# A change to a kernel

A Trainium2 kernel in Tile for eight cores. Each change is traced through the code before it is run; then its result is given, and at the end why.

## The inputs

From the reference program:

~~~python
kernel_name = 'mk_decoder_preln_d1_seqx_r4_385c3f'
~~~

The reference program's inputs, by name, type and shape, before any split over the cores:

~~~text
x: bfloat16 [8, 256, 512]
ctx_2048: bfloat16 [8, 256, 512]
L0_attn_Wq: bfloat16 [512, 512]
L0_attn_bq: bfloat16 [512]
L0_attn_Wk: bfloat16 [512, 512]
L0_attn_bk: bfloat16 [512]
L0_attn_Wv: bfloat16 [512, 512]
L0_attn_bv: bfloat16 [512]
L0_attn_Wo: bfloat16 [512, 512]
L0_attn_bo: bfloat16 [512]
L0_xattn_ssm_kernel: bfloat16 [32, 512]
L0_xattn_D: bfloat16 [32]
L0_ffn_w_router: bfloat16 [8, 512]
L0_ffn_w1: bfloat16 [8, 352, 512]
L0_ffn_w2: bfloat16 [8, 512, 352]
L0_ffn_w3: bfloat16 [8, 352, 512]
~~~

## The kernel

This version passes the check below.

~~~python
import math
import ml_dtypes
import numpy as np
import concourse.bass as bass
from concourse import mybir
from concourse.kernels.custom_comms.mesh import tile_mesh_allgather_device
from concourse.libnrt import ArmIdentity, PhysicalAddress, get_dma_mask_from_physical
BF = mybir.dt.bfloat16
F32 = mybir.dt.float32
ALU = mybir.AluOpType
ACT = mybir.ActivationFunctionType
AX = mybir.AxisListType
H, D, E = 16, 32, 512
NX, FE = 8, 352
CAP = 64
OFF = [0, 8, 15, 21, 26, 30, 33, 35, 36]
def input_shard_spec():
    batch = (("core_a", "core_b", "hbm"), None, None)
    return {"x": batch, "ctx_2048": batch}
def _slopes():
    start = 2 ** (-(2 ** -(math.log2(H) - 3)))
    return [start * start**i for i in range(H)]
def _aug_rows():
    bf = ml_dtypes.bfloat16
    a = np.zeros((128, 4, 2, 128), np.float32)
    sl = np.asarray(_slopes(), np.float32)
    for g in range(4):
        for c in range(4):
            a[32 * g + c, c] = 1.0
            a[32 * g + 4 + c, c] = 1.0
            rest = (sl[4 * c + g] * np.arange(256, dtype=np.float32)).reshape(2, 128)
            for r in range(3):
                term = rest.astype(bf).astype(np.float32)
                a[32 * g + 8 + r, c] = term
                rest = rest - term
    return a.astype(bf)
def kernel(tc, ins, outs):
    nc = tc.nc
    out = outs[0]
    slopes = _slopes()
    from contextlib import ExitStack
    with ExitStack() as es:
        cst = es.enter_context(tc.tile_pool(name="cst", bufs=1))
        wts = es.enter_context(tc.tile_pool(name="wts", bufs=1))
        big = es.enter_context(tc.tile_pool(name="big", bufs=1))
        wk = es.enter_context(tc.tile_pool(name="wk", bufs=2))
        sm = es.enter_context(tc.tile_pool(name="sm", bufs=4))
        dr = es.enter_context(tc.tile_pool(name="dr", bufs=1, space=bass.MemoryType.DRAM))
        pp = es.enter_context(tc.tile_pool(name="pp", bufs=7, space=bass.MemoryType.PSUM))
        es.enter_context(tc.manual_schedule())
        def ps(shape=(128, 512), dt=F32, tag="ps"):
            return pp.tile(list(shape), dt, tag=tag, name=tag, bufs={"ps": 6, "acc": 2}[tag])
        xin = big.tile([128, 2, E], BF, name="xin", tag="xin")
        nc.sync.dma_start(out=xin[:, 0, :], in_=ins["x"][0, 0:128, :])
        nc.scalar.dma_start(out=xin[:, 1, :], in_=ins["x"][0, 128:256, :])
        wqkvo = {}
        def load_w(n):
            w = wts.tile([128, 4, E], BF, name=n, tag=n)
            nc.sync.dma_start_transpose(out=w[:], in_=ins["L0_attn_" + n][:, :])
            wqkvo[n] = w
        kern = big.tile([32, 640], BF, name="kern")
        dcol = big.tile([32, 1], BF, name="dcol")
        brow = cst.tile([1, 2, E], BF, name="brow")
        bqk8 = cst.tile([8, 128], BF, name="bqk8")
        wrow = cst.tile([8, E], BF, name="wrow")
        aug_d = nc.inline_tensor(_aug_rows(), name="aug_rows")
        aug = cst.tile([128, 4, 2, 128], BF, name="aug")
        load_w("Wq")
        for i, n in enumerate(("bq", "bk")):
            nc.scalar.dma_start(out=bqk8[4 * i : 4 * i + 4, :], in_=ins["L0_attn_" + n][:].rearrange("(c p) -> c p", p=128))
        nc.scalar.dma_start(out=kern[:, 128:640], in_=ins["L0_xattn_ssm_kernel"][:, :])
        nc.scalar.dma_start(out=dcol[:], in_=ins["L0_xattn_D"][:].rearrange("(h o) -> h o", o=1))
        load_w("Wk")
        ctxT = big.tile([128, 4, 256], BF, name="ctxT")
        nc.sync.dma_start_transpose(out=ctxT[:], in_=ins["ctx_2048"][0])
        load_w("Wv")
        for i, n in enumerate(("bv", "bo")):
            nc.sync.dma_start(out=brow[0:1, i, :], in_=ins["L0_attn_" + n][:].rearrange("(o e) -> o e", o=1))
        nc.sync.dma_start(out=aug[:], in_=aug_d[:, :, :, :])
        nc.sync.dma_start(out=wrow[:], in_=ins["L0_ffn_w_router"][:, :])
        dist = cst.tile([128, 384], F32, name="dist")
        nc.gpsimd.iota(dist[:, 0:128], pattern=[[1, 128]], base=0, channel_multiplier=0,
                       allow_small_or_imprecise_dtypes=True)
        nc.gpsimd.iota(dist[:, 128:384], pattern=[[1, 256]], base=0, channel_multiplier=0,
                       allow_small_or_imprecise_dtypes=True)
        nc.gpsimd.affine_select(out=dist[:, 0:128], in_=dist[:, 0:128], pattern=[[-1, 128]], compare_op=ALU.is_ge,
                                fill=-1e30, base=0, channel_multiplier=1)
        nc.gpsimd.affine_select(out=dist[:, 128:384], in_=dist[:, 128:384], pattern=[[-1, 256]], compare_op=ALU.is_ge,
                                fill=-1e30, base=128, channel_multiplier=1)
        ident = cst.tile([128, 128], BF, name="ident")
        nc.gpsimd.memset(ident[:], 1.0)
        nc.gpsimd.affine_select(out=ident[:], in_=ident[:], pattern=[[-1, 128]], compare_op=ALU.is_equal,
                                fill=0.0, base=0, channel_multiplier=1)
        flip = cst.tile([128, 128], BF, name="flip")
        nc.gpsimd.memset(flip[:], 1.0)
        nc.gpsimd.affine_select(out=flip[:], in_=flip[:], pattern=[[1, 128]], compare_op=ALU.is_equal,
                                fill=0.0, base=-127, channel_multiplier=1)
        cmask = cst.tile([128, 1, 128], BF, name="cmask")
        nc.gpsimd.memset(cmask[:], 0.0)
        before = cst.tile([128, 128], BF, name="before")
        slots = cst.tile([128, NX, CAP], BF, name="slots")
        onec = cst.tile([128, 128], BF, name="onec")
        zeros = cst.tile([128, 512], BF, name="zeros")
        nc.vector.memset(zeros[:], 0.0)
        mhalf = cst.tile([128, 1], F32, name="mhalf")
        nc.vector.memset(mhalf[:], -0.5)
        ones = cst.tile([1, 128], BF, name="ones")
        nc.vector.memset(ones[:], 1.0)
        mm = big.tile([128, 2, 4, 32], BF, name="mm")
        nc.vector.memset(mm[:], 0.0)
        nc.vector.memset(mm[:, :, :, 8:11], 1.0)
        nc.vector.memset(kern[:, 0:128], 0.0)
        bias = big.tile([128, H, 384], F32, name="bias", tag="bias")
        def bias_rows(h0, h1):
            for h in range(h0, h1):
                nc.vector.tensor_scalar(bias[:, h, :], dist[:], float(slopes[h]), None, ALU.mult)
        acc_live = []
        def fill(n):
            p = ps(tag="acc" if not acc_live else "ps")
            for _ in range(n):
                nc.tensor.matmul(p[:], lhsT=zeros[:, 0:128], rhs=zeros[:], start=True, stop=True)
        class LN:
            def __init__(self, src, name, dst=None):
                self.src = src
                self.st = sm.tile([128, 6], F32, name="st", tag="st")
                self.mv = sm.tile([128, 2], F32, name="mv", tag="mv")
                self.ve = sm.tile([128, 1], F32, name="ve", tag="ve")
                self.rs = sm.tile([128, 1], F32, name="rs", tag="rs")
                self.y = wk.tile([128, E], BF, name=name, tag="lnout", bufs=2)[:] if dst is None else dst
            def stats(self):
                nc.vector.bn_stats(self.st[:], self.src)
                nc.vector.bn_aggr(self.mv[:], self.st[:])
                nc.vector.tensor_scalar(self.ve[:], self.mv[:, 1:2], 1e-5, None, ALU.add)
                nc.gpsimd.tensor_tensor(self.rs[:], self.ve[:], mhalf[:], ALU.pow)
                return self
            def apply(self):
                nc.vector.tensor_scalar(self.y, self.src, self.mv[:, 0:1], self.rs[:], ALU.subtract, ALU.mult)
                return self
            def transposed(self, dst):
                p = ps((128, 4, 128), BF)
                for c in range(4):
                    nc.tensor.transpose(p[:, c, :], self.y[:, c * 128 : (c + 1) * 128], ident[:])
                nc.scalar.copy(dst, p[:])
        xnT = big.tile([128, 4, 256], BF, name="xnT", tag="xnT")
        bias_rows(0, 4)
        fill(9)
        l0 = LN(xin[:, 0, :], "xn")
        l1 = LN(xin[:, 1, :], "xn")
        l0.stats()
        l1.stats()
        l0.apply()
        l1.apply()
        nc.gpsimd.affine_select(out=cmask[:, 0, :], in_=cmask[:, 0, :], pattern=[[1, 128]], compare_op=ALU.is_ge,
                                fill=-1e30, base=0, channel_multiplier=-1)
        va = big.tile([128, 2, H, 33], BF, name="va")
        nc.gpsimd.memset(va[:, :, :, 32:33], 1.0)
        nc.gpsimd.memset(before[:], 1.0)
        nc.gpsimd.affine_select(out=before[:], in_=before[:], pattern=[[1, 128]], compare_op=ALU.is_gt,
                                fill=0.0, base=0, channel_multiplier=-1)
        nc.gpsimd.iota(slots[:], pattern=[[0, NX], [1, CAP]], base=-128, channel_multiplier=0,
                       allow_small_or_imprecise_dtypes=True)
        nc.gpsimd.memset(onec[:], 1.0)
        permute = cst.tile([128, 128], BF, name="permute")
        nc.gpsimd.tensor_copy(permute[:].rearrange("p (j h) -> p j h", j=8), ident[:].rearrange("p (h j) -> p j h", j=8))
        l0.transposed(xnT[:, :, 0:128])
        l1.transposed(xnT[:, :, 128:256])
        scale = 1.0 / math.sqrt(D)
        bqkT = cst.tile([128, 8], F32, name="bqkT")
        p = ps((128, 8), BF)
        nc.tensor.transpose(p[:], bqk8[:], ident[0:8, 0:8])
        nc.vector.tensor_scalar(bqkT[:, 0:4], p[:, 0:4], scale, None, ALU.mult)
        nc.vector.tensor_copy(bqkT[:, 4:8], p[:, 4:8])
        nc.vector.tensor_add(kern[:, 128:129], kern[:, 128:129], dcol[:])
        kscr = dr.tile([32, 640], BF, name="kscr")
        nc.sync.dma_start(out=kscr[:, :], in_=kern[:])
        load_w("Wo")
        toep = big.tile([128, 16, 576], BF, name="toep", tag="toep")
        for p0 in (0, 8):
            for a in range(2):
                src = kscr[2 * p0 + a : 2 * p0 + a + 1, 1:513]
                src = bass.AP(tensor=src.tensor, offset=src.offset, ap=[[1, 64], [1280, 8], [1, 576]])
                nc.sync.dma_start(out=toep[64 * a : 64 * a + 64, p0 : p0 + 8, :], in_=src)
        wq, wkk, wv, wo = (wqkvo[n] for n in ("Wq", "Wk", "Wv", "Wo"))
        w13, w2c, w2pad = {}, {}, []
        def load_w13(e0):
            if e0 == 6:
                v = big.tile([128, 2, 4, 2 * FE], BF, name="w13_6")[:]
            else:
                v = wts.tile([128, 2, 4, 2 * FE], BF, name=f"w13_{e0}")[:]
            for a, n in enumerate(("L0_ffn_w1", "L0_ffn_w3")):
                nc.sync.dma_start_transpose(out=v[:, a], in_=ins[n][e0 : e0 + 2].rearrange("e f h -> (e f) h"))
            for e in (e0, e0 + 1):
                w13[e] = [v[:, a, :, (e - e0) * FE : (e - e0 + 1) * FE] for a in range(2)]
        def load_w2(e0, n):
            v = wts.tile([128, 3, n, E], BF, name=f"w2_{e0}")[:]
            rows = ins["L0_ffn_w2"][e0 : e0 + n].rearrange("e h f -> (e h) f")
            flat = v.rearrange("p a e f -> p a (e f)")
            nc.sync.dma_start_transpose(out=flat[:, 0:2], in_=rows[:, 0:256])
            nc.sync.dma_start_transpose(out=flat[:, 2:3], in_=rows[:, 224:352])
            for e in range(e0, e0 + n):
                w2c[e] = v[:, :, e - e0, :]
        def zero_pad(e0, n):
            for e in range(e0, e0 + n):
                nc.gpsimd.memset(w2c[e][0:32, 2, :], 0.0)
        load_w13(0)
        load_w2(0, 4)
        load_w13(2)
        load_w13(4)
        load_w2(4, 2)
        bias_rows(4, 16)
        qT = big.tile([128, 4, 256], BF, name="qT")
        kT = big.tile([128, 4, 256], BF, name="kT")
        def project(w, c2):
            p = ps((128, 2, 256))
            for cc in range(2):
                c = 2 * c2 + cc
                for k in range(4):
                    nc.tensor.matmul(p[:, cc, :], lhsT=w[:, k, c * 128 : (c + 1) * 128], rhs=xnT[:, k, :],
                                     start=(k == 0), stop=(k == 3), skip_group_check=True)
            return p
        kT2 = big.tile([128, 8, 8, 16], BF, name="kT2", tag="kT2")
        kv = big.tile([128, 8, 36, 16], BF, name="kv")
        y = big.tile([128, 4, 36, 32], BF, name="y")
        def flips():
            src = ctxT[:].rearrange("p l (h a i) -> p l h a i", a=2, i=8)
            for half in range(2):
                p = ps((128, 4, 16, 8))
                for a in range(2):
                    nc.tensor.matmul(p[64 * a : 64 * a + 64], lhsT=flip[:, 64 - 64 * half : 128 - 64 * half],
                                     rhs=src[:, :, :, a, :], start=True, stop=True, skip_group_check=True)
                for l in range(4):
                    nc.scalar.copy(kT2[:, 2 * l + half].rearrange("p i h -> p h i"), p[:, l])
        for c2 in range(2):
            p = project(wq, c2)
            for cc in range(2):
                c = 2 * c2 + cc
                nc.scalar.activation(qT[:, c, :], p[:, cc, :], ACT.Identity, bias=bqkT[:, c : c + 1], scale=scale)
        for c2 in range(2):
            p = project(wkk, c2)
            nc.vector.tensor_tensor(kT[:, 2 * c2 : 2 * c2 + 2, :], p[:],
                                    bqkT[:, 4 + 2 * c2 : 6 + 2 * c2].rearrange("p (c o) -> p c o", o=1)
                                    .to_broadcast([128, 2, 256]), ALU.add)
            if c2 == 0:
                flips()
        mneg = big.tile([128, 2, 4, 4], F32, name="mneg")
        mT = big.tile([128, 256], BF, name="mT")
        PT = big.tile([128, 3, 4, 4, 128], BF, name="PT", tag="PT")
        rm = {}
        def rm_mm(t, c0, g0):
            nk = 128 * (t + 1)
            cs = 4 // (t + 1)
            tiles = {g: ps((128, cs, nk)) for g in (g0, g0 + 1)}
            for cc in range(cs):
                for g in tiles:
                    r = slice(32 * g, 32 * g + 32)
                    nc.tensor.matmul(tiles[g][:, cc, :], lhsT=qT[r, c0 + cc, t * 128 : t * 128 + 128],
                                     rhs=kT[r, c0 + cc, 0:nk], start=True, stop=True, skip_group_check=True)
            rm[t, c0, g0] = tiles
        def rm_dve(t, c0, g0):
            nk = 128 * (t + 1)
            cs = 4 // (t + 1)
            for g, tile_ in rm.pop((t, c0, g0)).items():
                for cc in range(cs):
                    c = c0 + cc
                    h = 4 * c + g
                    junk = wk.tile([128, 256], BF, name="junk")
                    nc.vector.tensor_tensor_reduce(
                        out=junk[:, 0:nk], in0=tile_[:, cc, :],
                        in1=bias[:, h, 0:128] if t == 0 else bias[:, h, 128:384],
                        scale=-1.0, scalar=3.0e38, op0=ALU.add, op1=ALU.min,
                        accum_out=mneg[:, t, g, c : c + 1])
        def max_split(t):
            nc.vector.tensor_copy(mm[:, t, :, 0:4], mneg[:, t])
            nc.vector.tensor_tensor(mm[:, t, :, 4:8], mneg[:, t], mm[:, t, :, 0:4], ALU.subtract)
        def max_rows(t):
            p = ps((128, 128), BF)
            nc.tensor.transpose(p[:], mm[:, t].rearrange("p g r -> p (g r)"), ident[:])
            nc.scalar.copy(mT[:, t * 128 : t * 128 + 128], p[:])
        sc = {}
        def scores(t, kt, g0):
            qs = slice(t * 128, t * 128 + 128)
            tiles = {g: ps((128, 4, 128)) for g in (g0, g0 + 1)}
            if kt == t:
                for g in tiles:
                    nc.tensor.matmul(tiles[g][:], lhsT=ident[:], rhs=cmask[:].to_broadcast([128, 4, 128]),
                                     start=True, stop=False, skip_group_check=True)
            for c in range(4):
                for g in tiles:
                    r = slice(32 * g, 32 * g + 32)
                    nc.tensor.matmul(tiles[g][:, c, :], lhsT=kT[r, c, kt * 128 : kt * 128 + 128],
                                     rhs=qT[r, c, qs], start=(kt != t and c == 0), stop=False, skip_group_check=True)
            sc[t, kt, g0] = tiles
        def expo_mm(t, kt, g0):
            qs = slice(t * 128, t * 128 + 128)
            tiles = sc[t, kt, g0]
            for c in range(4):
                for g in tiles:
                    r = slice(32 * g, 32 * g + 32)
                    nc.tensor.matmul(tiles[g][:, c, :], lhsT=aug[r, c, kt, :],
                                     rhs=mT[r, qs], start=False, stop=True, skip_group_check=True)
        def expo_act(t, kt, g):
            nc.scalar.activation(PT[:, t + kt, g], sc[t, kt, g & 2][g][:], ACT.Exp)
        def expo(t, kt, g0):
            expo_mm(t, kt, g0)
            expo_act(t, kt, g0)
            expo_act(t, kt, g0 + 1)
            sc.pop((t, kt, g0))
        def v_proj(t):
            p = ps(tag="acc" if t == 0 else "ps")
            nc.tensor.matmul(p[:], lhsT=ones[:], rhs=brow[0:1, 0, :], start=True, stop=False)
            for k in range(4):
                nc.tensor.matmul(p[:], lhsT=xnT[:, k, t * 128 : (t + 1) * 128], rhs=wv[:, k, :],
                                 start=False, stop=(k == 3))
            nc.scalar.copy(va[:, t, :, 0:32], p[:].rearrange("p (h d) -> p h d", d=32))
        pv, oo = {}, {}
        def pv_mm(t):
            for hb in range(2):
                p = pv[t, hb] = ps((128, 8, 33))
                for hh in range(8):
                    h = 8 * hb + hh
                    c, g = h // 4, h % 4
                    for kt in range(t + 1):
                        nc.tensor.matmul(p[:, hh, :], lhsT=PT[:, t + kt, g, c, :], rhs=va[:, kt, h, :],
                                         start=(kt == 0), stop=(kt == t), skip_group_check=True)
        def pv_norm(t):
            o = oo[t] = wk.tile([128, E], BF, name="o")
            for hb in range(2):
                p = pv.pop((t, hb))
                rc = sm.tile([128, 8, 1], F32, name="rc", tag="rc")
                nc.vector.reciprocal(rc[:], p[:, :, 32:33])
                nc.vector.tensor_tensor(o[:, hb * 256 : (hb + 1) * 256].rearrange("p (h d) -> p h d", d=32),
                                        p[:, :, 0:32], rc[:].to_broadcast([128, 8, 32]), ALU.mult)
        def attn_tr(t):
            o = oo.pop(t)
            pT = ps((128, 4, 128), BF)
            for c in range(4):
                nc.tensor.transpose(pT[:, c, :], o[:, c * 128 : (c + 1) * 128], ident[:])
            oT = oo[t] = wk.tile([128, 4, 128], BF, name="oT")
            nc.scalar.copy(oT[:].rearrange("p c (j h) -> p c h j", j=8), pT[:].rearrange("p c (h j) -> p c h j", j=8))
        acc = {}
        def attn_pre(t):
            acc[t] = ps(tag="acc")
            nc.tensor.matmul(acc[t][:], lhsT=permute[:], rhs=xin[:, t, :], start=True, stop=False, skip_group_check=True)
            nc.tensor.matmul(acc[t][:], lhsT=ones[:], rhs=brow[0:1, 1, :], start=False, stop=False,
                             skip_group_check=True)
        def attn_wo(t):
            oT = oo.pop(t)
            for c in range(4):
                nc.tensor.matmul(acc[t][:], lhsT=oT[:, c, :], rhs=wo[:, c, :], start=False, stop=(c == 3),
                                 skip_group_check=True)
        def pairs(engine, i):
            n = 8 - i
            engine.tensor_tensor(kv[:, :, OFF[i] : OFF[i + 1], :], kT2[:, :, i:8, :],
                                 kT2[:, :, i : i + 1, :].to_broadcast([128, 8, n, 16]), ALU.mult)
        def conv(p0, n):
            tiles = [ps((128, 3, 4, 36)) for _ in range(2)]
            for hh in range(n):
                for d in range(-1, 7):
                    ob0 = (d + 1) // 2
                    for a in range(2):
                        r = slice(64 * a, 64 * a + 64)
                        nc.tensor.matmul(
                            tiles[a][:, hh, ob0:4, :],
                            lhsT=toep[r, p0 + hh, (d + 1) * 64 : (d + 1) * 64 + 128],
                            rhs=kv[r, 2 * ob0 - d : 7 - d : 2, :, p0 + hh],
                            start=(d == -1),
                            stop=(d == 6),
                            skip_group_check=True,
                        )
            for a in range(2):
                dst = y[:].rearrange("p l r (h a) -> p a h l r", a=2)[:, a, p0 : p0 + n]
                nc.scalar.copy(dst, tiles[a][:, 0:n])
        xn3T = big.tile([128, 4, 256], BF, name="xn3T", tag="xnT")
        wrt = cst.tile([128, 4, NX], BF, name="wrt")
        q2s = {}
        def router_weights():
            p = ps((128, 4, NX), BF)
            for c in range(4):
                nc.tensor.transpose(p[:, c, :], wrow[:, c * 128 : (c + 1) * 128], ident[0:8, 0:8])
            nc.scalar.copy(wrt[:], p[:])
        def q_t(ln, t):
            q2 = q2s[t] = wk.tile([128, 4, 8, 16], BF, name="q2")
            ln.transposed(q2[:].rearrange("p l i h -> p l (i h)"))
        def gate(t, i):
            P, q2 = Pb[:, t], q2s[t]
            hs = slice(16 * t, 16 * t + 16)
            n = 8 - i
            nc.vector.tensor_tensor(P[:, :, i, i:8, :], y[:, :, OFF[i] : OFF[i + 1], hs],
                                    q2[:, :, i : i + 1, :].to_broadcast([128, 4, n, 16]), ALU.mult)
            if i < 7:
                nc.vector.tensor_tensor(P[:, :, i + 1 : 8, i, :], y[:, :, OFF[i] + 1 : OFF[i + 1], hs],
                                        q2[:, :, i + 1 : 8, :], ALU.mult)
        def gate_sum(t, r):
            for l in range(4):
                nc.tensor.matmul(acc[t][:, l * 128 : (l + 1) * 128], lhsT=Pb[:, t, l, r].rearrange("p j h -> p (j h)"),
                                 rhs=ident[:], start=False, stop=(r == 7), skip_group_check=True)
        xn3 = big.tile([128, 2, E], BF, name="xn3")
        posm = big.tile([128, 2, NX, 1], BF, name="posm")
        cw = big.tile([128, 2, NX, 1], BF, name="cw")
        sel = big.tile([128, 2, NX], BF, name="sel")
        lg = big.tile([128, 2, NX], F32, name="lg")
        m8 = big.tile([128, 2, 8], F32, name="m8")
        count = big.tile([128, 1], F32, name="count")
        counts8 = big.tile([128, 8, 1], F32, name="counts8")
        counti = big.tile([128, 1], mybir.dt.int32, name="counti")
        def choose(t):
            pl = ps((128, NX))
            for c in range(4):
                nc.tensor.matmul(pl[:], lhsT=xn3T[:, c, t * 128 : t * 128 + 128], rhs=wrt[:, c, :],
                                 start=(c == 0), stop=(c == 3))
            nc.vector.max(m8[:, t], pl[:])
            nc.vector.tensor_scalar(sel[:, t], pl[:], m8[:, t, 1:2], None, ALU.is_ge)
            nc.vector.tensor_copy(lg[:, t], pl[:])
        def rank(t):
            p = ps((128, NX))
            nc.tensor.matmul(p[:], lhsT=before[:], rhs=sel[:, t], start=True, stop=True)
            nc.vector.scalar_tensor_tensor(posm[:, t, :, 0], sel[:, t], -128.0, p[:], ALU.mult, ALU.add)
        def one_hot(t, base):
            d = wk.tile([128, NX, CAP], BF, name="d")
            key = posm[:, t]
            if base:
                key = sm.tile([128, NX, 1], BF, name="key", tag="key")
                nc.vector.tensor_scalar(key[:], posm[:, t], float(-base), None, ALU.add)
                key = key[:]
            nc.vector.tensor_tensor(d[:], slots[:], key.to_broadcast([128, NX, CAP]), ALU.is_equal)
            return d
        def mix(t):
            df = sm.tile([128, 1], F32, name="df", tag="df")
            nc.vector.tensor_tensor(df[:], m8[:, t, 0:1], m8[:, t, 1:2], ALU.subtract)
            th = sm.tile([128, 1], F32, name="th", tag="th")
            nc.scalar.activation(th[:], df[:], ACT.Tanh, scale=0.5)
            return th
        def mix_rows(t, th):
            eq = sm.tile([128, NX], F32, name="eq", tag="eq")
            nc.vector.tensor_scalar(eq[:], lg[:, t], m8[:, t, 0:1], None, ALU.is_ge)
            wlo = sm.tile([128, 1], F32, name="wlo", tag="wlo")
            nc.vector.tensor_scalar(wlo[:], th[:], -0.5, 0.5, ALU.mult, ALU.add)
            mk = sm.tile([128, NX], F32, name="mk", tag="mk")
            nc.vector.tensor_scalar(mk[:], sel[:, t], wlo[:], None, ALU.mult)
            nc.vector.scalar_tensor_tensor(cw[:, t, :, 0], eq[:], th[:], mk[:], ALU.mult, ALU.add)
        def gather(t, d, tag):
            xg = wts.tile([128, 4, NX, CAP], BF, name="xg", tag=tag)
            for c in range(4):
                p = ps((128, NX, CAP))
                nc.tensor.matmul(p[:], lhsT=xn3[:, t, c * 128 : (c + 1) * 128], rhs=d[:], start=True, stop=True)
                (nc.vector.tensor_copy if c % 2 and t else nc.scalar.copy)(xg[:, c], p[:])
            return xg
        def back_dve(t, d):
            dw = wk.tile([128, NX, CAP], BF, name="dw")
            nc.vector.tensor_tensor(dw[:], d[:], cw[:, t].to_broadcast([128, NX, CAP]), ALU.mult)
            return dw
        def back_pe(dw):
            p = ps((128, 4, 128), BF)
            for q in range(4):
                nc.tensor.transpose(p[:, q, :], dw[:, 2 * q : 2 * q + 2, :].rearrange("p e s -> p (e s)"), ident[:])
            wt = wk.tile([128, 4, 128], BF, name="wt")
            nc.scalar.copy(wt[:], p[:])
            return wt
        fin = big.tile([128, 2, E], BF, name="fin", tag="xin")
        def gates_mm(xg, q):
            hh = []
            for a in range(2):
                p = ps((128, FE))
                for k in range(4):
                    for e in range(2):
                        nc.tensor.matmul(p[CAP * e : CAP * e + CAP], lhsT=xg[:, k, 2 * q + e, :],
                                         rhs=w13[2 * q + e][a][:, k, :],
                                         start=(k == 0), stop=(k == 3), skip_group_check=True)
                hh.append(p)
            s = wk.tile([128, FE], BF, name="s")
            nc.scalar.activation(s[:], hh[0][:], ACT.Silu)
            return s, hh[1]
        def gates_dve(sh):
            gw = wk.tile([128, FE], BF, name="gw")
            nc.vector.tensor_tensor(gw[:], sh[0][:], sh[1][:], ALU.mult)
            return gw
        def hidden_t(gw):
            p = ps((128, 3, 128), BF)
            for j, f0 in enumerate((0, 128, 224)):
                nc.tensor.transpose(p[:, j, :], gw[:, f0 : f0 + 128], ident[:])
            gT = wk.tile([128, 3, 128], BF, name="gT", bufs=3)
            nc.scalar.copy(gT[:], p[:])
            return gT
        yb_of = []
        def down(t, q, gw):
            p = ps()
            for j in range(3):
                for e in range(2):
                    nc.tensor.matmul(p[CAP * e : CAP * e + CAP], lhsT=gw[:, j, CAP * e : CAP * e + CAP], rhs=w2c[2 * q + e][:, j, :],
                                     start=(j == 0), stop=(j == 2), skip_group_check=True)
            nc.scalar.copy(yb_of[0][:, t, q, :], p[:])
        def combine(t, wt):
            for q in range(4):
                nc.tensor.matmul(acc[t][:], lhsT=wt[:, q, :], rhs=yb_of[0][:, t, q, :],
                                 start=False, stop=(q == 3), skip_group_check=True)
        def finish(t):
            nc.scalar.copy(fin[:, t, :], acc[t][:])
        def max_count():
            p = ps((128, 2, NX))
            for t in range(2):
                nc.tensor.matmul(p[:, t, :], lhsT=onec[:], rhs=sel[:, t], start=True, stop=True, skip_group_check=True)
            nc.vector.reduce_max(count[:], p[:].rearrange("p t e -> p (t e)"), axis=AX.X)
            with tc.collective(replica_groups=[list(range(8))], shared_outs=[counts8[:]], sems=1) as cc:
                cc.remote_dma_broadcast_einops(counts8[:], count[:], remote_sem=cc.sems[0],
                                               repeat="R p f -> S p R f")
                cc.wait_inc(cc.sems[0], 16, acquire=[counts8[:]])
        def chip_count():
            nc.vector.reduce_max(counti[:], counts8[:].rearrange("p r o -> p (r o)"), axis=AX.X)
        load_w13(6)
        load_w2(6, 2)
        rm_mm(0, 0, 0)
        rm_mm(0, 0, 2)
        rm_dve(0, 0, 0)
        rm_dve(0, 0, 2)
        max_split(0)
        for i in range(1, 8):
            pairs(nc.gpsimd, i)
        v_proj(0)
        rm_mm(1, 0, 0)
        rm_dve(1, 0, 0)
        scores(0, 0, 0)
        acc_live.append(1)
        fill(3)
        max_rows(0)
        fill(1)
        expo(0, 0, 0)
        rm_mm(1, 0, 2)
        rm_dve(1, 0, 2)
        scores(0, 0, 2)
        expo(0, 0, 2)
        rm_mm(1, 2, 0)
        rm_dve(1, 2, 0)
        fill(2)
        attn_pre(0)
        v_proj(1)
        pairs(nc.vector, 0)
        pv_mm(0)
        pv_norm(0)
        rm_mm(1, 2, 2)
        rm_dve(1, 2, 2)
        max_split(1)
        Pb = big.tile([128, 2, 4, 8, 8, 16], BF, name="P", tag="bias")
        conv(0, 2)
        attn_tr(0)
        conv(2, 3)
        max_rows(1)
        attn_wo(0)
        a0 = LN(acc[0][:], "qn").stats()
        conv(5, 3)
        scores(1, 1, 0)
        expo_mm(1, 1, 0)
        attn_pre(1)
        a0.apply()
        expo_act(1, 1, 0)
        q_t(a0, 0)
        expo_act(1, 1, 1)
        sc.pop((1, 1, 0))
        scores(1, 1, 2)
        expo(1, 1, 2)
        for i in range(8):
            gate(0, i)
        scores(1, 0, 0)
        expo(1, 0, 0)
        for r in range(3):
            gate_sum(0, r)
        scores(1, 0, 2)
        expo(1, 0, 2)
        pre = cst.tile([1, 1], BF, name="pre")
        nc.scalar.activation(pre[:], PT[0:1, 1, 3, 3, 127:128], ACT.Silu)
        for r in range(3, 8):
            gate_sum(0, r)
        b0 = LN(acc[0][:], "xn3", xn3[:, 0, :]).stats()
        conv(8, 3)
        pv_mm(1)
        yb_of.append(big.tile([128, 2, 4, E], BF, name="yb", tag="PT"))
        b0.apply()
        router_weights()
        b0.transposed(xn3T[:, :, 0:128])
        zero_pad(0, 4)
        pv_norm(1)
        conv(11, 2)
        choose(0)
        attn_tr(1)
        conv(13, 1)
        rank(0)
        th0 = mix(0)
        d0 = one_hot(0, 0)
        attn_wo(1)
        a1 = LN(acc[1][:], "qn").stats()
        xg0 = gather(0, d0, "Wq")
        conv(14, 2)
        a1.apply()
        q_t(a1, 1)
        for i in range(4):
            gate(1, i)
        h00 = gates_mm(xg0, 0)
        for r in range(4):
            gate_sum(1, r)
        g00 = gates_dve(h00)
        for i in range(4, 8):
            gate(1, i)
        h01 = gates_mm(xg0, 1)
        t00 = hidden_t(g00)
        for r in range(4, 8):
            gate_sum(1, r)
        b1 = LN(acc[1][:], "xn3", xn3[:, 1, :]).stats()
        g01 = gates_dve(h01)
        down(0, 0, t00)
        h02 = gates_mm(xg0, 2)
        b1.apply()
        t01 = hidden_t(g01)
        g02 = gates_dve(h02)
        b1.transposed(xn3T[:, :, 128:256])
        down(0, 1, t01)
        t02 = hidden_t(g02)
        choose(1)
        rank(1)
        zero_pad(4, 2)
        d1 = one_hot(1, 0)
        th1 = mix(1)
        mix_rows(0, th0)
        down(0, 2, t02)
        xg1 = gather(1, d1, "Wk")
        dw0 = back_dve(0, d0)
        max_count()
        zero_pad(6, 2)
        h03 = gates_mm(xg0, 3)
        wt0 = back_pe(dw0)
        h10 = gates_mm(xg1, 0)
        g03 = gates_dve(h03)
        t03 = hidden_t(g03)
        g10 = gates_dve(h10)
        mix_rows(1, th1)
        dw1 = back_dve(1, d1)
        h11 = gates_mm(xg1, 1)
        down(0, 3, t03)
        t10 = hidden_t(g10)
        combine(0, wt0)
        finish(0)
        g11 = gates_dve(h11)
        h12 = gates_mm(xg1, 2)
        wt1 = back_pe(dw1)
        down(1, 0, t10)
        t11 = hidden_t(g11)
        g12 = gates_dve(h12)
        h13 = gates_mm(xg1, 3)
        t12 = hidden_t(g12)
        down(1, 1, t11)
        g13 = gates_dve(h13)
        t13 = hidden_t(g13)
        down(1, 2, t12)
        down(1, 3, t13)
        combine(1, wt1)
        finish(1)
        land = dr.tile([2, 8, 128, E], BF, name="land")
        phys = {ArmIdentity(k, n=128).logical: k for k in range(128)}
        dst_rows = [land[t].rearrange("b (h j) e -> b j h e", j=8) for t in range(2)]
        with tc.collective(replica_groups=[list(range(8))], shared_outs=[land[:]], sems=2) as cc:
            for arm in tc.SwitchCoreId([mybir.EngineType.Pool], n=128):
                me = arm.logical % 8
                root = phys[arm.logical - me]
                if me == 0:
                    cc.wait_entry_barrier(synchronizes=[land[:]])
                    counts = [bin(get_dma_mask_from_physical(phys[arm.logical + r], root)).count("1")
                              for r in range(1, 8)]
                    for t in range(2):
                        cc.wait_inc(cc.sems[t], sum(counts), acquire=[land[t]])
                        nc.gpsimd.dma_start(out=out[1:8, t * 128 : (t + 1) * 128].rearrange("b t e -> b (t e)"),
                                            in_=land[t, 1:8].rearrange("b p e -> b (p e)"))
                else:
                    pa = PhysicalAddress.from_phys(root, node_id=arm.node_id_4)
                    for t in range(2):
                        cc.remote_dma(dst_rows[t][me], fin[:, t, :], remote_sem=cc.sems[t], pid=pa.pnc,
                                      routing_id=pa.rid, dma_engine_mask=get_dma_mask_from_physical(int(arm), root))
        for t in range(2):
            nc.sync.dma_start(out=out[0, t * 128 : (t + 1) * 128].rearrange("(h j) e -> j h e", j=8),
                              in_=fin[:, t, :])
        chip_count()
        most = nc.values_load(counti[0:1, 0:1], engines=(mybir.EngineType.PE, mybir.EngineType.DVE,
                                                         mybir.EngineType.Activation, mybir.EngineType.Pool),
                              min_val=0, max_val=128)
        with tc.If(most > CAP):
            for t in range(2):
                d = one_hot(t, CAP)
                xg = gather(t, d, "Wv")
                wt = back_pe(back_dve(t, d))
                for q in range(4):
                    down(t, q, hidden_t(gates_dve(gates_mm(xg, q))))
                combine(t, wt)
                finish(t)
            mine = dr.tile([256, E], BF, name="mine")
            every = dr.tile([8, 256, E], BF, name="every")
            for t in range(2):
                nc.gpsimd.dma_start(out=mine[t * 128 : (t + 1) * 128].rearrange("(h j) e -> j h e", j=8),
                                    in_=fin[:, t, :])
            tile_mesh_allgather_device(tc, every[:].rearrange("r t e -> (r t e)"), mine[:].rearrange("t e -> (t e)"),
                                       replica_groups=[list(range(8))], stream="rest")
            nc.gpsimd.dma_start(out=out[:, :, :].rearrange("b t e -> b (t e)"),
                                in_=every[:].rearrange("b t e -> b (t e)"))
~~~

## The check

Each version is built for the chip and then run in the instruction-level simulator with its race detector on. The run must end, and the outputs must be finite and agree with the reference within bounds. A version can fail by a data race, a semaphore race, a deadlock, NaN or inf, wrong values, a read of memory that it has not written, or a refusal by the build. The simulator fills memory that was never written with NaN and refuses most reads of bytes that still belong to an earlier tile. Tile gives a tile its slot at its first write; tiles of one tag take their slots in the order in which the code first writes them, while other ready work may be reordered; a deadlock over slots is found when the kernel is built.

## Change 1, to the kernel above

~~~diff
--- before.py
+++ after.py
@@ -142,7 +142,7 @@
                     nc.tensor.transpose(p[:, c, :], self.y[:, c * 128 : (c + 1) * 128], ident[:])
                 nc.scalar.copy(dst, p[:])
         xnT = big.tile([128, 4, 256], BF, name="xnT", tag="xnT")
-        bias_rows(0, 4)
+        bias_rows(0, 2)
         fill(9)
         l0 = LN(xin[:, 0, :], "xn")
         l1 = LN(xin[:, 1, :], "xn")
@@ -207,17 +207,13 @@
         load_w13(2)
         load_w13(4)
         load_w2(4, 2)
-        bias_rows(4, 16)
+        bias_rows(2, 16)
         qT = big.tile([128, 4, 256], BF, name="qT")
         kT = big.tile([128, 4, 256], BF, name="kT")
-        def project(w, c2):
-            p = ps((128, 2, 256))
-            for cc in range(2):
-                c = 2 * c2 + cc
-                for k in range(4):
-                    nc.tensor.matmul(p[:, cc, :], lhsT=w[:, k, c * 128 : (c + 1) * 128], rhs=xnT[:, k, :],
-                                     start=(k == 0), stop=(k == 3), skip_group_check=True)
-            return p
+        def project(w, c, p):
+            for k in range(4):
+                nc.tensor.matmul(p[:, c % 2, :], lhsT=w[:, k, c * 128 : (c + 1) * 128], rhs=xnT[:, k, :],
+                                 start=(k == 0), stop=(k == 3), skip_group_check=True)
         kT2 = big.tile([128, 8, 8, 16], BF, name="kT2", tag="kT2")
         kv = big.tile([128, 8, 36, 16], BF, name="kv")
         y = big.tile([128, 4, 36, 32], BF, name="y")
@@ -231,44 +227,48 @@
                 for l in range(4):
                     nc.scalar.copy(kT2[:, 2 * l + half].rearrange("p i h -> p h i"), p[:, l])
         for c2 in range(2):
-            p = project(wq, c2)
-            for cc in range(2):
-                c = 2 * c2 + cc
-                nc.scalar.activation(qT[:, c, :], p[:, cc, :], ACT.Identity, bias=bqkT[:, c : c + 1], scale=scale)
-        for c2 in range(2):
-            p = project(wkk, c2)
-            nc.vector.tensor_tensor(kT[:, 2 * c2 : 2 * c2 + 2, :], p[:],
-                                    bqkT[:, 4 + 2 * c2 : 6 + 2 * c2].rearrange("p (c o) -> p c o", o=1)
-                                    .to_broadcast([128, 2, 256]), ALU.add)
-            if c2 == 0:
-                flips()
+            p = ps((128, 2, 256))
+            for c in (2 * c2, 2 * c2 + 1):
+                project(wq, c, p)
+                nc.scalar.activation(qT[:, c, :], p[:, c % 2, :], ACT.Identity, bias=bqkT[:, c : c + 1], scale=scale)
+        p = ps((128, 2, 256))
+        project(wkk, 0, p)
+        project(wkk, 1, p)
+        nc.vector.tensor_tensor(kT[:, 0:2, :], p[:], bqkT[:, 4:6].rearrange("p (c o) -> p c o", o=1)
+                                .to_broadcast([128, 2, 256]), ALU.add)
+        flips()
+        p = ps((128, 2, 256))
+        project(wkk, 2, p)
         mneg = big.tile([128, 2, 4, 4], F32, name="mneg")
         mT = big.tile([128, 256], BF, name="mT")
         PT = big.tile([128, 3, 4, 4, 128], BF, name="PT", tag="PT")
         rm = {}
-        def rm_mm(t, c0, g0):
-            nk = 128 * (t + 1)
-            cs = 4 // (t + 1)
-            tiles = {g: ps((128, cs, nk)) for g in (g0, g0 + 1)}
-            for cc in range(cs):
-                for g in tiles:
+        def rm_mm0(c0, g0):
+            tile_ = rm[0, c0, g0] = ps((128, 2, 2, 128))
+            for cc in range(2):
+                for g in (g0, g0 + 1):
                     r = slice(32 * g, 32 * g + 32)
-                    nc.tensor.matmul(tiles[g][:, cc, :], lhsT=qT[r, c0 + cc, t * 128 : t * 128 + 128],
-                                     rhs=kT[r, c0 + cc, 0:nk], start=True, stop=True, skip_group_check=True)
-            rm[t, c0, g0] = tiles
+                    nc.tensor.matmul(tile_[:, g - g0, cc, :], lhsT=qT[r, c0 + cc, 0:128], rhs=kT[r, c0 + cc, 0:128],
+                                     start=True, stop=True, skip_group_check=True)
+        def rm_mm1(c0, g0):
+            tiles = rm[1, c0, g0] = [ps((128, 2, 256)) for _ in range(2)]
+            for cc in range(2):
+                for g in (g0, g0 + 1):
+                    r = slice(32 * g, 32 * g + 32)
+                    nc.tensor.matmul(tiles[g - g0][:, cc, :], lhsT=qT[r, c0 + cc, 128:256], rhs=kT[r, c0 + cc, :],
+                                     start=True, stop=True, skip_group_check=True)
         def rm_dve(t, c0, g0):
             nk = 128 * (t + 1)
-            cs = 4 // (t + 1)
-            for g, tile_ in rm.pop((t, c0, g0)).items():
-                for cc in range(cs):
-                    c = c0 + cc
-                    h = 4 * c + g
+            tiles = rm.pop((t, c0, g0))
+            for g in (g0, g0 + 1):
+                for cc in range(2):
+                    h = 4 * (c0 + cc) + g
                     junk = wk.tile([128, 256], BF, name="junk")
                     nc.vector.tensor_tensor_reduce(
-                        out=junk[:, 0:nk], in0=tile_[:, cc, :],
+                        out=junk[:, 0:nk], in0=tiles[:, g - g0, cc, :] if t == 0 else tiles[g - g0][:, cc, :],
                         in1=bias[:, h, 0:128] if t == 0 else bias[:, h, 128:384],
                         scale=-1.0, scalar=3.0e38, op0=ALU.add, op1=ALU.min,
-                        accum_out=mneg[:, t, g, c : c + 1])
+                        accum_out=mneg[:, t, g, c0 + cc : c0 + cc + 1])
         def max_split(t):
             nc.vector.tensor_copy(mm[:, t, :, 0:4], mneg[:, t])
             nc.vector.tensor_tensor(mm[:, t, :, 4:8], mneg[:, t], mm[:, t, :, 0:4], ALU.subtract)
@@ -508,48 +508,54 @@
             nc.vector.reduce_max(counti[:], counts8[:].rearrange("p r o -> p (r o)"), axis=AX.X)
         load_w13(6)
         load_w2(6, 2)
-        rm_mm(0, 0, 0)
-        rm_mm(0, 0, 2)
+        rm_mm0(0, 0)
+        rm_mm0(0, 2)
+        project(wkk, 3, p)
+        for c in (2, 3):
+            nc.scalar.activation(kT[:, c, :], p[:, c % 2, :], ACT.Identity, bias=bqkT[:, 4 + c : 5 + c])
         rm_dve(0, 0, 0)
         rm_dve(0, 0, 2)
+        rm_mm0(2, 0)
+        rm_mm0(2, 2)
+        rm_dve(0, 2, 0)
+        rm_dve(0, 2, 2)
         max_split(0)
         for i in range(1, 8):
             pairs(nc.gpsimd, i)
         v_proj(0)
-        rm_mm(1, 0, 0)
+        rm_mm1(0, 0)
         rm_dve(1, 0, 0)
         scores(0, 0, 0)
         acc_live.append(1)
-        fill(3)
+        fill(1)
         max_rows(0)
         fill(1)
         expo(0, 0, 0)
-        rm_mm(1, 0, 2)
+        rm_mm1(0, 2)
         rm_dve(1, 0, 2)
         scores(0, 0, 2)
         expo(0, 0, 2)
-        rm_mm(1, 2, 0)
+        rm_mm1(2, 0)
         rm_dve(1, 2, 0)
-        fill(2)
+        pairs(nc.vector, 0)
         attn_pre(0)
+        attn_pre(1)
+        rm_mm1(2, 2)
         v_proj(1)
-        pairs(nc.vector, 0)
         pv_mm(0)
-        pv_norm(0)
-        rm_mm(1, 2, 2)
         rm_dve(1, 2, 2)
         max_split(1)
+        pv_norm(0)
         Pb = big.tile([128, 2, 4, 8, 8, 16], BF, name="P", tag="bias")
         conv(0, 2)
         attn_tr(0)
+        max_rows(1)
         conv(2, 3)
-        max_rows(1)
         attn_wo(0)
         a0 = LN(acc[0][:], "qn").stats()
         conv(5, 3)
         scores(1, 1, 0)
         expo_mm(1, 1, 0)
-        attn_pre(1)
         a0.apply()
         expo_act(1, 1, 0)
         q_t(a0, 0)
~~~

### Trace

1. Hunks in order.
- (a) `bias_rows(0, 4)` becomes `bias_rows(0, 2)`, and `bias_rows(4, 16)` becomes `bias_rows(2, 16)`: tile `bias`.
- (b) `project(w, c, p)` now fills one half of a tile that the caller supplies: tag `ps`, one bank of 2 x 256 fp32.
- (c) q: one `p` per c2, with project and activation alternating per c. k: c 0 and 1 are evacuated together, then `flips()`, then a new `p` gets c = 2 only.
- (d) `rm_mm` is split. `rm_mm0` uses one `ps` tile (128, 2, 2, 128) for two values of g; `rm_mm1` uses one (128, 2, 256) tile for each g. `rm_dve` is re-indexed.
- (e) Schedule: `rm_mm0` four times, `project(wkk, 3, p)` after the first two, kT c 2 and 3 evacuated by ScalarE, `fill` counts reduced, `attn_pre(1)`, `pairs(nc.vector, 0)`, `rm_mm1(2, 2)`, `v_proj(1)`, `pv_norm(0)` and `max_rows(1)` moved.

2. Bias. Rows 0-1 are written early and rows 2-15 later, both on VectorE. The first reader is `rm_dve(0, 0, 0)`, which comes after both calls in the code. All 16 rows are written exactly once. Closed by `bias_rows(2, 16)`.

3. Halves of `p` for q. For c2 = 0: `project(wq, 0, p)` writes `p[:, 0, :]`, ScalarE reads it, then `project(wq, 1, p)` writes `p[:, 1, :]` of the same bank. Can PE write while ScalarE reads? Tile tracks overlap by bank within a tensor and serialises two different engines, so PE waits for the activation. The start matmul of c = 1 clears the bank's written-bits but not its data, and the group of c = 0 is already complete. That costs time only. All K is 128 here, so there are no separate row tiles.

4. The k tile held open. `project(wkk, 2, p)` runs, then two `rm_mm0` calls, then `project(wkk, 3, p)`. Is the name `p` rebound in between? The intervening defs use their own local `p`, and `load_w13(6)` and `load_w2(6, 2)` assign none in the kernel's scope. The tile is the same one. ScalarE then reads `p[:, 0, :]` and `p[:, 1, :]` with `bias=bqkT[:, 4 + c : 5 + c]`, a [128,1] F32 operand: columns 6 and 7, written earlier by `bqkT[:, 4:8]`. The values equal the old VectorE add.

5. `rm_mm0(0, 0)`, by hand. The tile holds 2*2*128 fp32 = 512 fp32 = 2 KiB, exactly one bank. Trips:
- cc = 0, g = 0: operands on partitions 0-31, output `tile_[:, 0, 0, :]`, columns 0-127, all 128 partitions.
- cc = 0, g = 1: operands on partitions 32-63, output `tile_[:, 1, 0, :]`, columns 256-383, the same bank, all 128 partitions.
- cc = 1, g = 0: columns 128-255; cc = 1, g = 1: columns 384-511.
The row of the tile position follows the operands' start partition, so consecutive matmuls sit in row tiles 0 and 32 with K = 32.

6. Question: does anything order these two matmuls? They are on one engine, and Tile gives two TensorE instructions only queue order. The Trainium skill's TensorE page states that matmuls in different row groups run concurrently, starting about 4 ns apart. So the second streams while the first is still writing. N = 128 gives each a duration far above 4 ns.

7. Question: may two row tiles write one bank together? The Trainium skill's PSUM page says no: different row tiles may not access the same PSUM bank at the same time, software must separate them, and two such writes into one bank and quadrant raise the collision error at four or more fp32 columns. Here each of the two writes is 128 columns wide and touches all four quadrants. Disjoint columns do not help, because the conflict is by bank and quadrant. No semaphore stands between the matmuls, since there is no other engine in the loop. The suspicion is followed to the failure: a PSUM bank conflict.

8. Does the unchanged code do the same elsewhere, which would make this reading doubtful? `scores` and `expo_mm` use `tiles[g]`, one bank for each g. `conv` uses `tiles[a]` for its row halves 64a. `flips` and `gates_mm` share a bank only between column tiles, with all 128 rows and disjoint partitions. In `attn_pre` and `v_proj` the K = 1 matmul shares row group 0 with the full-height matmul beside it. The removed `rm_mm` also had `tiles = {g: ps(...)}`. Only `rm_mm0` puts two disjoint row tiles in one bank; `rm_mm1` keeps `tiles[g - g0]` separate.

9. The remaining places: `rm_dve`. For t = 0 it reads `tiles[:, g - g0, cc, :]`, for t = 1 `tiles[g - g0][:, cc, :]`. Head h = 4*(c0+cc)+g and output column c0+cc agree with the writers. Calls (0,0), (0,2), (2,0), (2,2) cover 16 heads for t = 0 before `max_split(0)`, and the same four cover t = 1 before `max_split(1)`. kT c 2 and 3 are written before `rm_mm0(2, 0)`.

10. Slots of `ps` (six). Around the join: `p`, then four `rm_mm0` tiles make five, then `rm_mm1(0, 0)` takes two, reusing slots freed by `flips`' copies or `p`'s activations, which wait only on earlier PE work. Later: `rm_mm1(2, 0)` two, `rm_mm1(2, 2)` two, `v_proj(1)` one, `pv_mm(0)` two: the seventh needs a slot freed by `rm_dve(1, 2, 0)`, which precedes on VectorE. `conv(0, 2)` needs slots freed by `rm_dve(1, 2, 2)` and the `v_proj(1)` copy, neither waiting on conv. No cycle.

11. Slots of `acc` (two). First writes in order: `fill(9)`, `v_proj(0)`, `acc[0]`, `acc[1]`. `acc[1]` takes the slot of `v_proj(0)`, released by its copy into `va`. `fill` after `acc_live.append(1)` uses `ps`. The earlier `attn_pre(1)` therefore closes; its inputs `xin`, `permute`, `brow` and `ones` exist by then.

12. `Pb` shares the tag of `bias`; its first write is in `gate(0, 0)`, after `rm_dve(1, 2, 2)`, the last bias read. `pv_norm(0)` still precedes `attn_tr(0)`, and `max_split(1)` precedes `max_rows(1)`. These moves are sound.

13. Weighing: the schedule moves, slot counts and indices close. The one fault is in `rm_mm0`, met at its first two matmuls on every schedule: adjacent row tiles 0 and 32 write the same bank with nothing ordering them. The values might look right in a model that executes matmuls one by one, but a race detector should report the bank conflict first. The forecast is a PSUM conflict between the two row tiles.

Verdict before the run: it fails with a data race (chance of passing: 9 in 100).

### Result

The version failed with a data race.

~~~text
concourse.bass_interp.WorkerRaceCondition: Worker process crashed during simulation: 1 (exit code 1), 2 (exit code 1), 3 (exit code 1), 4 (exit code 1), 5 (exit code 1), 6 (exit code 1), 7 (exit code 1), 8 (exit code 1)
Worker 1 raised bass_rust.PsumBankConflict: PSUM bank conflict (core 0): PE WRITE(ps_349) and the earlier PE WRITE(ps_349) both use PSUM bank 5, partitions 0-31, and nothing orders them: the earlier instruction is PE instruction #102 and engine PE is only synchronized with PE instructions through #84. PSUM collision: two Tensor Engine matmuls from different row tiles (stationary operands at SBUF partitions 0 and 32, tiling mode 32x128) write the same PSUM bank quadrant (partitions 0-127 and 0-127) without ordering. The PE array runs different row tiles of one tiling mode concurrently; on trn2  [cut]
Prior Instruction I-350 :  PE Matmult wait:S[DVE_88]>=34 out=[dt.float32@ps_349_set:[[512, 128], [1, 128]]] in=[dt.bfloat16@kT_273_set:[[1024, 32], [1, 128]], dt.bfloat16@qT_272_set:[[1024, 32], [1, 128]]] start_tensor_calc=True stop_tensor_calc=True tile_size=(32, 128) tile_position=(0, 0) ldweights=False  layer=timed_kernel
Current Instruction I-351 :  PE Matmult out=[dt.float32@ps_349_set+256:[[512, 128], [1, 128]]] in=[dt.bfloat16@kT_273_set+32768:[[1024, 32], [1, 128]], dt.bfloat16@qT_272_set+32768:[[1024, 32], [1, 128]]] start_tensor_calc=True stop_tensor_calc=True tile_size=(32, 128) tile_position=(32, 0) ldweights=False  layer=timed_kernel
Prior Instruction Traceback:
File "kernel.py", line 511, in kernel
rm_mm0(0, 0)
File "kernel.py", line 251, in rm_mm0
nc.tensor.matmul(tile_[:, g - g0, cc, :], lhsT=qT[r, c0 + cc, 0:128], rhs=kT[r, c0 + cc, 0:128],
~~~

## Trying a fix

Steps 5 to 7 found it: I-350 and I-351 are `rm_mm0(0, 0)`'s first two matmuls, row tiles 0 and 32, both writing `ps_349` in bank 5. The message is cut after "on trn2". A repair needs one `ps` tile per g, as `rm_mm1` has.

~~~diff
--- before.py
+++ after.py
@@ -245,9 +245,9 @@
         rm = {}
         def rm_mm0(c0, g0):
-            tile_ = rm[0, c0, g0] = ps((128, 2, 2, 128))
+            tiles = rm[0, c0, g0] = [ps((128, 2, 128)) for _ in range(2)]
             for cc in range(2):
                 for g in (g0, g0 + 1):
                     r = slice(32 * g, 32 * g + 32)
-                    nc.tensor.matmul(tile_[:, g - g0, cc, :], lhsT=qT[r, c0 + cc, 0:128], rhs=kT[r, c0 + cc, 0:128],
+                    nc.tensor.matmul(tiles[g - g0][:, cc, :], lhsT=qT[r, c0 + cc, 0:128], rhs=kT[r, c0 + cc, 0:128],
                                      start=True, stop=True, skip_group_check=True)
         def rm_mm1(c0, g0):
@@ -266,5 +266,5 @@
                     junk = wk.tile([128, 256], BF, name="junk")
                     nc.vector.tensor_tensor_reduce(
-                        out=junk[:, 0:nk], in0=tiles[:, g - g0, cc, :] if t == 0 else tiles[g - g0][:, cc, :],
+                        out=junk[:, 0:nk], in0=tiles[g - g0][:, cc, :],
                         in1=bias[:, h, 0:128] if t == 0 else bias[:, h, 128:384],
                         scale=-1.0, scalar=3.0e38, op0=ALU.add, op1=ALU.min,
~~~

Each bank now receives one row tile only. The risk is the slot count of `ps`: the open `p` and four tiles make five of six. `rm_mm0(2, 0)` takes the sixth and the slot of `p` or of an early score tile, and `rm_mm0(2, 2)` waits for `rm_dve(0, 0, 0)`. Those readers come earlier in the code and wait on none of the new tiles, so no cycle forms. A second fault hidden in the moved schedule remains possible but unlikely. Chance of passing: 88 in 100.

The patched version passed the check.

The pass confirms that one bank for each g removes the conflict; the patched version was not run on a chip. The patch cures the fault. It gives up sharing a bank between two values of g, so t = 0 takes eight tiles instead of four. The forecast's "wait on none of the new tiles" holds only for the tiles of `rm_mm0(2, 0)` and `rm_mm0(2, 2)`: `rm_dve(0, 0, 0)` does read the new tiles of `rm_mm0(0, 0)`, which stands earlier, so no cycle forms.

## Why change 1 failed

The deciding rule is in the Trainium skill's PSUM page: TensorE matmuls from different row tiles of one tiling mode must not write the same PSUM bank quadrant unordered. Before the change, `tiles = {g: ps((128, cs, nk)) for g in (g0, g0 + 1)}` protected these matmuls.

The fault is real on a chip: the skill measured error 1004 for two row tiles in one bank and quadrant at four or more fp32 columns.

The trace in hindsight. Step 7 decided it, on the operand partitions and column ranges of step 5.

Step 10 is false in "`conv(0, 2)` needs slots freed by `rm_dve(1, 2, 2)` and the `v_proj(1)` copy". From `rm_mm1(2, 0)` to the second conv tile there are 2 + 2 + 1 + 2 + 2 = 9 tiles on six slots, so three must be freed: `rm_dve(1, 2, 0)` frees two, and either of the named instructions can free the third. The same step's "the seventh needs a slot freed by `rm_dve(1, 2, 0)`" is too narrow as well: the `v_proj(1)` copy, which stands before `pv_mm(0)` in the code, can also free one. No cycle follows either way.

The patched version keeps the halves of `p`, the held k tile and the schedule moves examined in steps 3, 4, 11 and 12, so the check accepts those.

To carry over. When a change packs the outputs of several matmuls with K below 128 into one PSUM tile, compare the start partitions of their operands: different row tiles of one tiling mode must not write the same bank quadrant unordered, even when their output columns are disjoint. Tile adds no such order between two TensorE instructions, so under Tile give each row tile its own PSUM tile.
